# A change to a kernel

A Trainium2 kernel in raw Bass. Each change is traced through the code before it is run; then its result is given, and at the end why.

## The inputs

From the reference program:

~~~python
kernel_name = 'mk_macaron_d1_jaxref_r8_90f93d'
~~~

The reference program's inputs, by name, type and shape:

~~~text
L0_attn_input_sequence: float32 [4, 1024, 128]
L0_attn_Wk: float32 [128, 128]
L0_attn_bk: float32 [128]
L0_attn_gk: float32 [128]
L0_attn_betak: float32 [128]
L0_attn_Wq: float32 [128, 128]
L0_attn_bq: float32 [128]
L0_attn_gq: float32 [128]
L0_attn_betaq: float32 [128]
L0_attn_Wv: float32 [128, 128]
L0_attn_bv: float32 [128]
L0_attn_gv: float32 [128]
L0_attn_betav: float32 [128]
L0_ffn_wqkv: float32 [2, 128, 1536]
L0_ffn_q_scale: float32 [2, 64]
L0_ffn_k_scale: float32 [2, 64]
L0_ffn_wo: float32 [2, 512, 128]
L0_ffn_ln_g: float32 [2, 128]
L0_ffn_ln_b: float32 [2, 128]
L0_ffn_w1: float32 [2, 128, 682]
L0_ffn_b1: float32 [2, 682]
L0_ffn_w2: float32 [2, 341, 128]
L0_ffn_b2: float32 [2, 128]
~~~

## The kernel

This version passes the check below. Parts that the changes do not touch are left out, as marked.

~~~python
from contextlib import ExitStack
import numpy as np
import concourse.bass as bass
from concourse import mybir
ALU = mybir.AluOpType
ACT = mybir.ActivationFunctionType
AX = mybir.AxisListType.X
F32 = mybir.dt.float32
BF16 = mybir.dt.bfloat16
F32R = mybir.dt.float32r
P = 128
DIM = 128
HEADS = 8
DH = 64
WIN = 64
INNER = HEADS * DH
HID = DIM * 4 * 2 // 3
DEPTH = 2
SEQS = 4
SLEN = 1024
TILES = SLEN // P
ITERS = DEPTH * SEQS
NT = ITERS * TILES
PAIRS = HEADS // 2
CH = [(0, 128), (128, 128), (256, HID - 256)]
EPS = 1e-5
QK_SCALE = float(DH) ** 0.5
HALF = TILES // 2
TH, QKV, TQK, ATT, WO, FFN_IN = 1, 2, 4, 5, 6, 7
BURST = TILES + FFN_IN - 1
LAST = (ITERS - 1) * TILES + BURST
KQV, LN_OUT, LN_IN = 0, 3 * TILES, 4 * TILES
SLOTS = 5 * TILES
class Tile:
    def __init__(self, c, stack):
        self.c = c
        self.i = c % TILES
        self.first = stack * NT
    def count(self, back=0, every=1, unit=1):
        return ((self.c - back + self.first) // every + 1) * unit
    def loads(self):
        return self.c // TILES // SEQS + (self.first // NT * DEPTH + 1)
def need(eng, sem, count):
    if count > 0:
        eng.wait_ge(sem, count)
def pipeline(step, stack, after=None):
    def tile_of(g):
        def f(skew):
            c = g - skew
            return Tile(c, stack) if 0 <= c < NT else None
        return f
    def burst_of(g):
        if (g - BURST) % TILES or g < BURST:
            return None
        return (g - BURST) // TILES + stack * ITERS
# ... lines 56 to 59 left out
AHEAD = TILES + 1
DRAIN = NT + QKV
ROWS = SEQS * TILES
def row(g):
    return (g, *divmod(g, TILES)) if 0 <= g < ROWS else None
def prepared(g, j):
    s, r = divmod(g + AHEAD - j, TILES)
    return s if r == 0 and 1 <= s < SEQS else None
def build(nc, x_in, w_attn, b_attn, kq_gain, v_gain, wqkv, qk_gain, wo_in, ln_gb, w1_in, b1_in, w2_in,
          b2_in, rope_in, mask_in, ident_in, out):
    stream = nc.dram_tensor("stream", [DEPTH + 1, SEQS, SLEN + 1, DIM], F32, kind="Internal").ap()
    rope_d = nc.dram_tensor("rope_d", [DEPTH, P, TILES, 2, 2, DH], F32, kind="Internal").ap()
    qkv_d = nc.dram_tensor("qkv_d", [DEPTH, P, 2, 3 * INNER], F32, kind="Internal").ap()
    w1_d = nc.dram_tensor("w1_d", [DEPTH, P, 2, 2 * HID], F32, kind="Internal").ap()
    mid = nc.dram_tensor("mid", [SEQS, SLEN, DIM], F32, kind="Internal").ap()
    with ExitStack() as ctx:
        def sb(name, shape, dt=F32):
            return ctx.enter_context(nc.sbuf_tensor(name, shape, dt))
        def ps(name, cols):
            return ctx.enter_context(nc.psum_tensor(name, [P, cols], F32))
        def sem(name):
            return ctx.enter_context(nc.semaphore(name))
        def sems(name, n):
            return [sem(f"{name}{k}") for k in range(n)]
# ... lines 84 to 131 left out
        o_n = sb("o_n", [P, INNER])
        oT = sb("oT", [P, PAIRS, P])
# ... lines 134 to 157 left out
        QK = ps("QK", 1024)
        VB = ps("VB", 512)
        SC = ps("SC", 1024)
        TO = ps("TO", 1536)
        TT, OB = TO[:, 0:1024], TO[:, 1024:1536]
# ... lines 163 to 205 left out
        s_o = sem("s_o")
        s_rsum = sem("s_rsum")
        s_on = sem("s_on")
        s_to = sem("s_to")
        s_oT = sem("s_oT")
        s_y = sem("s_y")
# ... lines 212 to 222 left out
        s_w1 = sem("s_w1")
        s_gelu = sem("s_gelu")
        s_act2 = sem("s_act2")
        s_w2 = sem("s_w2")
        s_xn = sem("s_xn")
        s_st = sem("s_st")
        g_in = sems("g_in", SEQS)
# ... lines 230 to 296 left out
        def x_m(s):
            return x_mid if s else x_2b
        def y_n(s):
            return y_in if s else pT2
        def z_n(s):
            return z if s else z_0
        k_T = (rope_c[:], kT[:].rearrange("d c s k -> d (c s k)"))
        q_T = (rope_s[:], sq[:])
        v_n = (v_g[:], qT[:].rearrange("p b c t -> p (b c t)").rearrange("p (t c) -> p t c", c=DIM))
        x_o = (x_2, x_2b)
        def fr(ap):
            return ap.bitcast(F32R)
        def product(mm, dst, left, right):
            for k, (a, b) in enumerate(((0, 0), (0, 1), (1, 0))):
                last = mm(dst, fr(left(a)), fr(right(b)), start=(k == 0), stop=(k == 2))
            return last
        def flat(buf):
            return buf[:].rearrange("p t c -> p (t c)") if len(buf.shape) == 3 else buf[:]
        def tokens(buf):
            return buf[:] if len(buf.shape) == 3 else buf[:].rearrange("p (t c) -> p t c", t=TILES)
        def banks(k):
            src = TT if k % 2 == 0 else QK
            return src[:, 0:512], src[:, 512:1024]
        def summed():
            o = TO[:, 512:1536].rearrange("q (e x) -> q e x", e=2)[:, :, 0:PAIRS * (DH + 1)]
            return o.rearrange("q e (c d) -> q e c d", d=DH + 1)
        def qk(ap):
            return ap.rearrange("p (t h d) -> p t h d", t=2, d=DH)
        def rows(ap):
            return ap.rearrange("(t p) c -> p t c", p=P)
        def stack_done(eng, stack):
            eng.wait_ge(s_st, (stack + 1) * ITERS * 32 + 16)
        @block.sync
        def _(sp):
            for s in range(SEQS):
                sp.dma_start(arrived[s][:], rows(x_in[s])).then_inc(g_in[s], 16)
            for dst, src in ((rope_raw, rope_in.rearrange("p t a b d -> p (t a b d)")), (qkv_raw[0], wqkv[0]),
                             (qkv_raw[1], wqkv[1]), (ident[:], ident_in), (mask_f[:], mask_in),
                             (w_1raw, w1_in.rearrange("l c n -> c l n")),
                             (w_kqv[:], w_attn), (kq_gb[:], kq_gain), (ln_gb_sb[:], ln_gb),
# ... lines 337 to 341 left out
                             (gains[:, :, :, 1, 32:64], qk_gain[:, :, 0:32].partition_broadcast(P))):
                sp.dma_start(dst, src).then_inc(s_w, 16)
            sp.dma_start(b_1raw[:], b1_in).then_inc(s_w, 16)
            sp.wait_ge(s_zero, ZEROED)
            sp.dma_start(stream[:, :, 0, :].rearrange("l s c -> (l s) c"), zeros[0:(DEPTH + 1) * SEQS, :]).then_inc(s_st, 16)
            def store_tables(l):
                for part in range(2):
                    sp.dma_start(rope_d[l, :, part * HALF:part * HALF + HALF].rearrange("p t a b d -> p t (a b d)"),
                                 rope_of[l][part]).then_inc(s_tab, 16)
                    sp.dma_start(qkv_d[l, :, part], qkv_of[l][part]).then_inc(s_tab, 16)
                    sp.dma_start(w1_d[l, :, part], w1_of[l][part]).then_inc(s_tab, 16)
            def load_rope(l, i):
                sp.dma_start(rope[:, i], rope_d[l, :, i]).then_inc(s_rope[i], 16)
            def load_ffn(l, whole=True):
                if whole:
                    sp.dma_start(w_1[:], w1_d[l]).then_inc(s_ffnw, 16)
                sp.dma_start(b_1[:], b_1all[:, l]).then_inc(s_ffnw, 16)
                sp.dma_start(b_2[:], b_2all[:, l]).then_inc(s_ffnw, 16)
                for c, (at, n) in enumerate(CH):
                    sp.dma_start(w_2[0:n, c, :], w2_in[l, at:at + n, :]).then_inc(s_ffnw, 16)
            def load_qkv(l):
                sp.dma_start(w_qkv[:], qkv_d[l]).then_inc(s_qkvw, 16)
            def load_wo(l):
                sp.dma_start(w_o[:], wo_in[l].rearrange("(c p) n -> p c n", p=P)).then_inc(s_wow, 16)
            def loads(t, l, s):
                i, k = t.i, t.i % 4
                base = P * i
                sp.dma_start(x_att[:, i, :], stream[l, s, base + 1:base + 1 + P, :]).then_inc(s_x[i], 16)
                sp.dma_start(h[:, k, 0:64], stream[l, s, base + 1:base + 1 + P, 0:64]).then_inc(s_h[k], 16)
                sp.dma_start(h[:, k, 64:128], stream[l, s, base:base + P, 64:128]).then_inc(s_h[k], 16)
            def moves(tile):
                if t := tile(QKV):
                    a, k = t.i % 2, t.i
                    need(sp, s_vown, t.count())
                    sp.dma_start(v_prev[0:64, k, :], v_own[0:64, k, :]).then_inc(s_vlo[a], 16)
                    sp.dma_start(v_prev[64:128, (k + 1) % TILES, :], v_own[64:128, k, :]).then_inc(s_vup[a], 16)
                if t := tile(WO):
                    i, k = t.i, t.i % 4
                    need(sp, s_xm, t.count())
                    sp.dma_start(h2[:, k, 0:64], x_mid[:, i, 0:64]).then_inc(s_h2[k], 16)
                    sp.dma_start(h2[1:128, k, 64:128], x_mid[0:127, i, 64:128]).then_inc(s_h2[k], 16)
                    before = x_mid[127:128, i - 1, 64:128] if i else zeros[0:1, 0:64]
                    sp.dma_start(h2[0:1, k, 64:128], before).then_inc(s_h2[k], 16)
            def store(l, s, n):
                for half in range(2):
                    need(sp, s_xn, n * 2 + (half + 1))
                    a, b = half * HALF, (half + 1) * HALF
                    sp.dma_start(rows(stream[l + 1, s, 1 + a * P:1 + b * P, :]), x_new[:, a:b, :]).then_inc(s_st, 16)
            def stack(k):
                first = k * ITERS
                def iteration(n, at=(), after_burst=None):
                    l, s = divmod(n, SEQS)
                    for j in range(TILES):
                        def tile(skew):
                            c = n * TILES + j - skew
                            return Tile(c, k) if 0 <= c < NT else None
                        if j == 0 and l > 0:
                            need(sp, s_st, (first - 1 + n) * 32 + 16)
                        if j == 0 and l == 0 and k == 1:
                            sp.wait_ge(g_new[s], 16)
                        loads(tile(0), l, s)
# ... lines 403 to 405 left out
                        moves(tile)
                        if j == BURST - TILES and n:
                            lb, sb_ = divmod(n - 1, SEQS)
                            store(lb, sb_, n - 1 + first)
                            if after_burst:
                                after_burst()
                def wait_tile(s_, n, unit=1):
                    need(sp, s_, (n + k * NT + 1) * unit)
# ... lines 414 to 425 left out
                def last_of_attention():
                    attention_stores(SEQS - 1)
                    sp.wait_ge(g_o, ROWS)
                    for s in range(SEQS - 1):
                        sp.wait_ge(g_mid[s], 16)
                        sp.dma_start(tokens(kept[s]), rows(mid[s])).then_inc(g_fin[s], 16)
# ... lines 432 to 441 left out
                def rope_after(i):
                    def do():
                        wait_tile(s_rot, m + i)
                        load_rope(1, i)
                    return do
                iteration(SEQS - 1, [(i + 3, rope_after(i)) for i in range(TILES - 3)])
                def after_qkv():
                    wait_tile(s_v, m + TILES - 1)
                    load_qkv(1)
                def after_wo():
                    wait_tile(s_y, m + TILES - 1)
                    load_wo(1)
                iteration(SEQS, [(0, rope_after(5)), (1, rope_after(6)), (2, after_qkv), (2, rope_after(7)), (6, after_wo)],
                          lambda: load_ffn(1))
                for n in range(SEQS + 1, ITERS - 1):
                    iteration(n)
                def half_step_loads():
                    sp.dma_start(x_2b[:], rows(x_in[0])).then_inc(g_ld, 16)
                    sp.dma_start(v_g[:], rows(stream[DEPTH, 0, 1:, :])).then_inc(g_ld, 16)
                iteration(ITERS - 1, () if k else [(0, half_step_loads)])
                for g in range(NT, LAST + 1):
                    moves(lambda skew: Tile(g - skew, k) if 0 <= g - skew < NT else None)
                if k == 0:
                    sp.dma_start(x_att[:], rows(x_in[1])).then_inc(g_ld, 16)
                    sp.wait_ge(s_o, NT)
                    sp.dma_start(x_h1, rows(stream[DEPTH, 1, 1:, :])).then_inc(g_ld, 16)
                store(1, SEQS - 1, first + ITERS - 1)
            stack(0)
            stack_done(sp, 0)
            def attention_loads(s):
                sp.wait_ge(g_x1, s)
                sp.dma_start(x_att[:], rows(x_in[s])).then_inc(g_ld, 16)
                sp.dma_start(x_b2[:], rows(stream[DEPTH, s, 1:, :])).then_inc(g_ld, 16)
            def attention_stores(s):
                sp.wait_ge(g_x2, (s + 1) * TILES)
                sp.dma_start(rows(mid[s]), x_o[s % 2][:]).then_inc(g_mid[s], 16)
                sp.wait_ge(g_on, s + 1)
                sp.dma_start(rows(stream[0, s, 1:, :]), x_new[:]).then_inc(g_new[s], 16)
# ... lines 480 to 499 left out
        def _(pe):
            mm = nc.tensor.matmul
            def transpose(dst, src):
                return nc.tensor.transpose(dst, src, ident[:])
            pe.wait_ge(s_w, N_CONST)
            pe.wait_ge(s_cast, 2)
# ... lines 506 to 513 left out
            def probs_transposed(t, half):
                pe.wait_ge(s_p, t.count(unit=2) + (half - 1))
                for hd in range(4 * half, 4 * half + 4):
                    last = transpose(TT[:, hd * P:hd * P + P], probs[:, t.i % 2, hd, :])
                last.then_inc(s_tp, 1)
            def masked(t, bank):
                m = 1 if t.i == 0 else 0
                mm(SC[:, bank * 512:bank * 512 + 512], ident_b[:],
                   mask_b[:, m:m + 1, :].to_broadcast([P, 4, P]), start=True, stop=False,
                   skip_group_check=True)
            def scored(t):
                i, b = t.i, t.i % 2
                sc = SC[:, :].rearrange("q (e c s k) -> q e c s k", e=2, c=PAIRS, s=2)
                for c in range(PAIRS):
                    for w in range(2):
                        for e in range(2):
# ... lines 530 to 534 left out
                            else:
                                keys = kT[d, c, 2:0:-1, :] if b else kT[d, c, 0:4:3, :]
                            last = mm(sc[q, e, c, 0:keys.shape[1], :], qT[d, b, c, q], keys,
                                      start=False, stop=True, skip_group_check=True)
                last.then_inc(s_s, 1)
            def step(stack):
                def f(tile, burst, before):
                    if t := tile(TQK):
                        b = t.i % 2
                        pe.wait_ge(s_qr, t.count())
                        pe.wait_ge(s_kr, t.count())
                        if t2 := tile(QKV + 1):
                            pe.wait_ge(s_rot, t2.count())
                            pe.wait_ge(s_sq, t2.count())
                        for m, src in ((1, k_r), (0, q_r)):
                            for c in range(PAIRS):
                                last = transpose(QK[:, m * 512 + c * P:m * 512 + c * P + P], src[:, b, c * P:c * P + P])
                            last.then_inc(s_tqk, 1)
                    if t := tile(ATT):
                        probs_transposed(t, 0)
                    if t := tile(WO):
                        if t.i == 0:
                            pe.wait_ge(s_wow, t.loads() * 16)
                        pe.wait_ge(s_oT, t.count())
                        if before is not None:
                            pe.wait_ge(s_xn, before * 2 + 2)
                        for c in range(PAIRS):
                            last = mm(OB[:, 0:DIM], oT[:, c, :], w_o[:, c, :], start=(c == 0), stop=(c == PAIRS - 1))
                        last.then_inc(s_y, 1)
                    if t := tile(QKV):
                        i, b = t.i, t.i % 2
                        if i == 0:
                            pe.wait_ge(s_qkvw, t.loads() * 16 - 15)
                        pe.wait_ge(s_hl, t.count())
                        if t2 := tile(TQK):
                            pe.wait_ge(s_qT, t2.count())
                            pe.wait_ge(s_kT, t2.count())
                        else:
                            need(pe, s_rot, t.count(back=1))
                            need(pe, s_sq, t.count(back=1))
                        for m, signal in ((0, s_q), (1, s_k)):
                            product(mm, QK[:, m * 512:m * 512 + 512], lambda x: hT[:, b, x, :],
                                    lambda x: w_qkv[:, x, m * 512:m * 512 + 512]).then_inc(signal, 1)
                        if t2 := tile(FFN_IN + 1):
                            pe.wait_ge(s_h2l, t2.count())
                        if before is not None:
                            pe.wait_ge(s_xn, before * 2 + 1)
                        product(mm, VB[:], lambda x: hT[:, b, x, :], lambda x: w_qkv[:, x, 1024:1536]).then_inc(s_v, 1)
                    if t := tile(ATT):
                        b = t.i % 2
                        pe.wait_ge(s_vlo[b], t.count(every=2, unit=16))
                        if t.c > 0:
                            pe.wait_ge(s_vup[1 - b], t.count(back=1, every=2, unit=16))
                        need(pe, s_on, t.count(back=1))
                        probs_transposed(t, 1)
                    if t := tile(TQK):
# ... lines 591 to 595 left out
                        scored(t)
                    if t := tile(ATT):
                        b = t.i % 2
                        pe.wait_ge(s_pTa, t.count())
                        need(pe, s_xm, t.count(back=1))
                        for hd in range(HEADS):
                            for w, v in ((0, v_prev), (1, v_own)):
                                c, e = divmod(hd, 2)
                                last = mm(summed()[64 * w:64 * w + 64, e, c, :], pT[:, e * PAIRS + c, 64 * w:64 * w + 64],
                                          v[:, t.i, hd * (DH + 1):(hd + 1) * (DH + 1)], start=True, stop=True)
                        last.then_inc(s_o, 1)
                    if t := tile(TH):
                        pe.wait_ge(s_h[t.i % 4], t.count(every=4, unit=32))
                        need(pe, s_vown, t.count(back=1))
                        need(pe, s_hl, t.count(back=1))
                        transpose(VB[:, 0:P], h[:, t.i % 4, :]).then_inc(s_th, 1)
                    if t := tile(FFN_IN):
                        pe.wait_ge(s_h2n, t.count())
                        if t2 := tile(QKV):
                            pe.wait_ge(s_vown, t2.count())
                        else:
                            pe.wait_ge(s_h2l, t.count(back=1))
                        transpose(VB[:, P:2 * P], h2n[:, t.i % 2, :]).then_inc(s_th2, 1)
                    if t := tile(ATT):
                        pe.wait_ge(s_on, t.count())
                        for c in range(PAIRS):
                            last = transpose(OB[:, c * P:c * P + P], o_n[:, c * P:c * P + P])
                        last.then_inc(s_to, 1)
                    if burst is not None:
                        ffn(tile, burst)
                return f
            def ffn(tile, n):
                last_in = tile(FFN_IN)
                pe.wait_ge(s_ffnw, last_in.loads() * 96 - 15)
                def w1_pair(k):
                    half, c = divmod(k, 3)
                    at, m = CH[c]
                    a, g = banks(k)
                    if k >= 2:
                        pe.wait_ge(s_act2, n * 6 + (k - 1))
                    if k == 1 and n == ITERS - 1:
                        pe.wait_ge(g_z, TILES)
                    if k == 1 and (t := tile(QKV)):
                        pe.wait_ge(s_rot, t.count())
                        pe.wait_ge(s_sq, t.count())
                    if k == 3:
                        pe.wait_ge(s_h2l, last_in.count())
                    for dst, col in ((g, HID + at), (a, at)):
                        product(mm, dst[0:m], lambda x: w_1[:, x, col:col + m],
                                lambda x: h2T[:, x, half * 512:half * 512 + 512]).then_inc(s_w1, 1)
                def w2_half(half):
                    dst = VB if half == 0 else OB
                    pe.wait_ge(s_act2, n * 6 + (3 * half + 3))
                    if half == 0:
                        if t := tile(TH):
                            pe.wait_ge(s_hl, t.count())
                    elif t := tile(ATT):
                        pe.wait_ge(s_oT, t.count())
                    for q in range(HALF):
                        for c, (at, m) in enumerate(CH):
                            last = mm(dst[:, q * DIM:q * DIM + DIM], act2[0:m, half, c, q * P:q * P + P],
                                      w_2[0:m, c, :], start=(c == 0), stop=(c == 2))
                    last.then_inc(s_w2, 1)
                for k in range(6):
                    w1_pair(k)
                w2_half(0)
                w2_half(1)
            def projected(s, i):
                if i == 0:
                    pe.wait_ge(g_yT, s * 2 + 2)
                else:
                    pe.wait_ge(g_z, s * TILES + i)
                mm(VB[:, 0:384], y_T[:, i * P:i * P + P],
                   w_kqv[:, :, :].rearrange("p a b -> p (a b)"), start=True, stop=True).then_inc(g_pr, 1)
            def y_turned(s, half):
                if half == 0:
                    pe.wait_ge(g_yn, s + 1)
                    need(pe, g_kT, s * 4)
                else:
                    pe.wait_ge(g_yT, s * 2 + 1)
                for i in range(HALF):
                    last = transpose(VB[:, i * P:i * P + P], y_in[:, half * HALF + i, :])
                last.then_inc(g_ty, 1)
            def z_turned(s, m, half):
                n = 2 * m + half
                if half == 0:
                    pe.wait_ge(g_zn, s * 2 + (m + 1))
                if n:
                    pe.wait_ge(g_kT, s * 4 + n)
                else:
                    pe.wait_ge(g_z, s * TILES + TILES)
                for i in range(HALF):
                    last = transpose(VB[:, i * P:i * P + P], z[:, half * HALF + i, m * DIM:m * DIM + DIM])
                last.then_inc(g_tk, 1)
            def after(g):
# ... lines 691 to 697 left out
                if g == DRAIN + 3:
                    for i in range(TILES):
                        if i < 4:
                            pe.wait_ge(g_yT, 2)
                        else:
                            pe.wait_ge(g_z, i - 3)
                        dst = QK if i % 4 >= 2 else SC
                        mm(dst[:, i % 2 * 512:i % 2 * 512 + 384], y_T[:, i * P:i * P + P],
                           w_kqv[:, :, :].rearrange("p a b -> p (a b)"), start=True, stop=True).then_inc(g_pr, 1)
                if g == DRAIN + 5:
                    for m, dst in ((0, SC), (1, QK)):
                        pe.wait_ge(g_zn, m + 1)
                        for half in range(2):
# ... lines 711 to 714 left out
            pipeline(step(0), 0, after)
            pe.wait_ge(s_xn, ITERS * 2)
            for g in range(-1, ROWS + 2):
                if t := row(g):
                    g, s, i = t
                    dst = QK if g % 2 else SC
                    if i == 0:
                        pe.wait_ge(g_kT, s * 4 + 4)
# ... lines 723 to 739 left out
                if t := row(g - 1):
# ... lines 741 to 743 left out
                    for m in range(TILES):
                        last = transpose(TT[:, m * P:m * P + P], probs[:, k % 2, m, :])
                    last.then_inc(g_tp, 1)
                if (s := prepared(g, 3)) is not None:
# ... lines 748 to 750 left out
                if t := row(g - 2):
# ... lines 752 to 754 left out
                    if i == 0:
                        pe.wait_ge(g_vg, s * 2 + 2)
                    src = pT2 if k % 2 else pT
                    for m in range(TILES):
                        last = mm(OB[:, 0:DIM], src[:, m, :], v_n[s % 2][:, m, :], start=(m == 0), stop=(m == TILES - 1))
# ... lines 760 to 775 left out
        def _(dve):
# ... lines 777 to 783 left out
            def stats(tile, slot):
                return v.bn_stats(st_g[:, slot, :], tile)
            def stats_fence(signal, n):
                dve.wait_ge(signal, n * 2 - 1)
                v.tensor_copy(fence[:], zeros[:, 0:1]).then_inc(signal, 1)
            def aggregate(slot):
                for k in range(slot, slot + TILES):
                    last = v.bn_aggr(mv_g[:, k, :], st_g[:, k, :])
                return last
            def normalise(dst, src, slot):
                for k in range(TILES):
                    m = slot + k
                    last = v.tensor_scalar(dst[:, k, :], src[:, k, :], mv_g[:, m, 0:1], rs_g[:, m:m + 1],
                                           ALU.subtract, ALU.mult)
                return last
# ... lines 799 to 812 left out
            def rotation(l, i, n):
                at = i % HALF
                return v.tensor_tensor(rope_of[l][i // HALF][:, at:at + n], rope_raw.rearrange("p (t m) -> p t m", t=TILES)[:, i:i + n],
                                       gains[:, l].rearrange("p a b d -> p (a b d)").unsqueeze(1).to_broadcast([P, n, 4 * DH]),
                                       ALU.mult)
# ... lines 818 to 838 left out
            def shifted_in(s, i):
# ... lines 840 to 850 left out
                else:
                    src = (QK if i % 4 >= 2 else SC)[:, i % 2 * 512:i % 2 * 512 + 512]
                v.tensor_tensor(z_n(s)[:, i, :], src[:, 0:384], b_kqv[:], ALU.add).then_inc(g_z, 1)
            def z_stats(s, i):
                dve.wait_ge(g_z, s * TILES + (i + 1))
                for m in range(3):
                    last = stats(z_n(s)[:, i, m * DIM:m * DIM + DIM], KQV + m * TILES + i)
                if i == TILES - 1:
                    last.then_inc(g_stk, 1)
            def z_moments(s):
                stats_fence(g_stk, s + 1)
                need(dve, g_rsk, s * 4)
                need(dve, g_nbv, s)
                for m in range(3):
                    aggregate(KQV + m * TILES).then_inc(g_mvk, 1)
            def z_normalised(s, m):
                dve.wait_ge(g_rsk, s * 4 + (2 * m + 2))
                zz = z_n(s)[:, :, m * DIM:m * DIM + DIM]
                normalise(zz, zz, KQV + m * TILES).then_inc(g_zn, 1)
            def y_normalised(s):
                dve.wait_ge(g_rsi, s * 2 + 2)
                if s >= 2:
                    dve.wait_ge(g_ty, s * 2)
                    dve.wait_ge(g_xy, s)
                normalise(y_n(s), x_m(s), LN_IN).then_inc(g_yn, 1)
            def joined(s):
                dve.wait_ge(g_ld, s * 32 + 32)
                need(dve, g_xy, s)
                v.scalar_tensor_tensor(out=flat(x_m(s)), in0=(flat(v_g), x_h1.rearrange("p t c -> p (t c)"), flat(x_b2), flat(x_b2))[s], scalar=0.5, in1=flat(x_att if s else x_2b),
                                       op0=ALU.mult, op1=ALU.add).then_inc(g_x1, 1)
            def joined_stats(s, tiles):
                dve.wait_ge(g_x1, s + 1)
                for k in tiles:
                    last = stats(x_m(s)[:, k, :], LN_IN + k)
                return last
            def joined_moments(s, last):
                last.then_inc(g_sti, 1)
                stats_fence(g_sti, s + 1)
                need(dve, g_rsi, s * 2)
                aggregate(LN_IN).then_inc(g_mvi, 1)
            def input_stage(s):
                joined(s)
                joined_moments(s, joined_stats(s, range(TILES)))
# ... lines 894 to 910 left out
            def highest(t, half):
                dve.wait_ge(s_s, t.count())
                v.tensor_reduce(top[:, t.i % 2, 4 * half:4 * half + 4],
                                SC[:, half * 512:half * 512 + 512].rearrange("q (h k) -> q h k", h=4),
                                AX, ALU.max).then_inc(s_mx, 1)
            def shifted(t, half):
                hd = slice(4 * half, 4 * half + 4)
                dve.wait_ge(s_mx, t.count(unit=2) + (half - 1))
                v.scalar_tensor_tensor(out=shift[:, t.i % 2, hd], in0=top[:, t.i % 2, hd], scalar=-1.0,
                                       in1=qgain[:, t.i % 2, :].rearrange("p (c e) -> p e c", e=2)[:, half], op0=ALU.mult, op1=ALU.mult).then_inc(s_sh, 1)
            def clipped(t):
                b = t.i % 2
                dve.wait_ge(s_n2, t.count())
                v.tensor_scalar(clip2[:, b, 8:16], norm2[:, b, 8:16], 1e-24, None, ALU.max).then_inc(s_cl, 1)
                need(dve, s_qg, t.count(back=2))
                v.tensor_scalar(clip2[:, b, 0:8], norm2[:, b, 0:8], 1e-24, QK_SCALE ** -2,
                                ALU.max, ALU.mult).then_inc(s_cl, 1)
            def step(tile, burst, before):
                if before is not None:
                    for half in range(2):
                        dve.wait_ge(s_w2, before * 2 + (half + 1))
                        if half == 0:
                            if before == ITERS:
                                dve.wait_ge(g_new[SEQS - 1], 16)
                            dve.wait_ge(s_xb2, tile(FFN_IN + 1).count())
                            dve.wait_ge(s_st, before * 32 + 16)
                        src = (VB if half == 0 else OB)[:, :].rearrange("p (t c) -> p t c", t=HALF)
                        v.tensor_tensor(x_new[:, half * HALF:half * HALF + HALF, :], src,
                                        x_b2[:, half * HALF:half * HALF + HALF, :], ALU.add).then_inc(s_xn, 1)
                if t := tile(QKV + 1):
                    clipped(t)
# ... lines 942 to 945 left out
                if t := tile(WO):
                    i = t.i
                    dve.wait_ge(s_y, t.count())
                    dve.wait_ge(s_x[i], t.count(every=TILES, unit=16))
                    need(dve, s_xb2, t.count(back=2))
                    v.tensor_tensor(x_mid[:, i, :], OB[:, 0:DIM], x_att[:, i, :], ALU.add).then_inc(s_xm, 1)
                if t := tile(FFN_IN):
                    dve.wait_ge(s_st2, t.count())
# ... lines 954 to 981 left out
                if t := tile(ATT):
# ... lines 983 to 987 left out
                    v.tensor_tensor(o_n[:].rearrange("q (c e d) -> q e c d", c=PAIRS, e=2), summed()[:, :, :, 0:DH],
                                    rsums[:, b, :].rearrange("q (e c) -> q e c", e=2).unsqueeze(3).to_broadcast([P, 2, PAIRS, DH]),
                                    ALU.mult).then_inc(s_on, 1)
                if t := tile(TQK):
                    highest(t, 1)
# ... lines 993 to 1013 left out
                if burst is not None:
                    n = burst
                    for k in range(6):
                        if n == ITERS - 1:
                            z_stats(0, k + 1)
                        half, c = divmod(k, 3)
# ... lines 1020 to 1028 left out
            for g in range(-1, ROWS + 3):
# ... lines 1030 to 1045 left out
                if t := row(g):
                    g, s, i = t
                    b = g % 2
                    dve.wait_ge(g_s, g + 1)
                    v.tensor_reduce(nm_g[:, b:b + 1], (QK if b else SC)[:, :], AX, ALU.max, negate=True).then_inc(g_nm, 1)
                if (s := prepared(g, 1)) is not None:
                    y_normalised(s)
# ... lines 1053 to 1073 left out
                if t := row(g - 2):
# ... lines 1075 to 1078 left out
                    if i == 0:
                        dve.wait_ge(g_xy, s + 1)
                    v.scalar_tensor_tensor(out=x_o[s % 2][:, i, :], in0=OB[:, 0:DIM], scalar=rl_g[:, b:b + 1],
                                           in1=x_o[s % 2][:, i, :], op0=ALU.mult, op1=ALU.add).then_inc(g_x2, 1)
                    dve.wait_ge(g_x2, k + 1)
# ... lines 1084 to 1097 left out
        def _(act):
            def copy(dst, src):
                return nc.scalar.activation(dst, src, ACT.Copy)
            def exponentials(t, half):
                b = t.i % 2
                act.wait_ge(s_sh, t.count(unit=2) + (half - 1))
                for hd in range(4 * half, 4 * half + 4):
                    last = nc.scalar.activation(probs[:, b, hd, :], SC[:, hd * P:hd * P + P], ACT.Exp,
                                                bias=shift[:, b, hd:hd + 1], scale=qgain[:, b, hd % 4 * 2 + half:hd % 4 * 2 + half + 1])
                last.then_inc(s_p, 1)
            def step(tile, burst, before):
                if t := tile(TQK):
                    b = t.i % 2
                    act.wait_ge(s_tqk, t.count(unit=2) - 1)
                    need(act, s_s, t.count(back=1))
                    copy(kT[:, :, 2 * b:2 * b + 2, :].rearrange("d c s k -> d c (s k)"),
                         QK[:, 512:1024].rearrange("d (c t) -> d c t", c=PAIRS)).then_inc(s_kT, 1)
                    act.wait_ge(s_tqk, t.count(unit=2))
                    copy(qT[:, b], QK[:, 0:512].rearrange("d (c t) -> d c t", c=PAIRS)).then_inc(s_qT, 1)
                if t := tile(ATT):
                    exponentials(t, 1)
                if t := tile(QKV):
                    b = t.i % 2
                    act.wait_ge(s_v, t.count())
                    need(act, s_o, t.count(back=TILES - 1))
                    if t.c >= 2:
                        act.wait_ge(s_vlo[b], t.count(back=2, every=2, unit=16))
                        act.wait_ge(s_vup[b], t.count(back=2, every=2, unit=16))
                    copy(v_own[:, t.i, :].rearrange("p (h d) -> p h d", h=HEADS)[:, :, 0:DH],
                         VB[:].rearrange("p (h d) -> p h d", h=HEADS)).then_inc(s_vown, 1)
                if t := tile(ATT):
                    need(act, s_o, t.count(back=1))
                    act.wait_ge(s_tp, t.count(unit=2))
                    copy(pT[:], TT[:].rearrange("k (h q) -> k h q", h=HEADS)).then_inc(s_pTa, 1)
                if t := tile(QKV):
                    need(act, s_n2, t.count(back=1))
                    act.wait_ge(s_rot, t.count())
                    nc.scalar.activation(sq[:], QK[:], ACT.Square).then_inc(s_sq, 1)
                if t := tile(TQK):
                    need(act, s_tp, t.count(back=2, unit=2))
                    exponentials(t, 0)
                if t := tile(TH):
                    act.wait_ge(s_th, t.count())
                    if t2 := tile(FFN_IN):
                        act.wait_ge(s_th2, t2.count())
                    need(act, s_v, t.count(back=2))
                    copy(fr(hT[:, t.i % 2, 0, :]), VB[:, 0:P]).then_inc(s_hT, 1)
                if t := tile(FFN_IN):
                    act.wait_ge(s_th2, t.count())
                    copy(fr(h2T[:, 0, t.i * P:t.i * P + P]), VB[:, P:2 * P]).then_inc(s_h2T, 1)
                if t := tile(ATT):
                    act.wait_ge(s_to, t.count())
                    need(act, s_y, t.count(back=1))
                    copy(oT[:], OB[:].rearrange("d (c t) -> d c t", c=PAIRS)).then_inc(s_oT, 1)
                if burst is not None:
                    n = burst
                    for k in range(6):
                        c = k % 3
                        m = CH[c][1]
                        act.wait_ge(s_w1, n * 12 + (2 * k + 1))
                        if k >= 2:
                            act.wait_ge(s_act2, n * 6 + (k - 1))
                        nc.scalar.activation(gelu[0:m, k % 2, :], banks(k)[1][0:m], ACT.Gelu,
                                             bias=b_1[0:m, 3 + c:4 + c]).then_inc(s_gelu, 1)
            act.wait_ge(s_w, N_CONST)
            for l in (1, 0):
                copy(fr(qkv_of[l][0]), qkv_raw[l]).then_inc(s_hi, 1)
                act.wait_ge(s_fold, 1)
                copy(fr(w1_of[l][0]), w_1ln[:, l, :]).then_inc(s_hi, 1)
            act.wait_ge(s_tab, 6 * 16)
            act.wait_ge(s_zero, ZEROED)
            act.wait_ge(s_vone, 1)
            def normalise(dst, src, slot):
                for k in range(TILES):
                    n = slot + k
                    last = nc.scalar.activation(dst[:, k, :], src[:, k, :], ACT.Identity,
                                                bias=nb_g[:, n:n + 1], scale=rs_g[:, n:n + 1])
                return last
            def y_moved(s, half):
                act.wait_ge(g_ty, s * 2 + (half + 1))
                if half == 0:
                    need(act, g_pr, s * TILES)
                src = VB[:] if s else SC[:, half * 512:half * 512 + 512]
                copy(y_T[:, half * 512:half * 512 + 512], src).then_inc(g_yT, 1)
            def z_moved(s, m, half):
                act.wait_ge(g_tk, s * 4 + (2 * m + half + 1))
                src = VB[:] if s else (QK if m else SC)[:, half * 512:half * 512 + 512]
                nc.scalar.activation((q_T if m else k_T)[s % 2][:, half * 512:half * 512 + 512], src, ACT.Identity,
                                     bias=kq_gb[:, 2 * m + 1:2 * m + 2], scale=kq_gb[:, 2 * m:2 * m + 1]).then_inc(g_kT, 1)
            def v_normalised(s):
                act.wait_ge(g_nbv, s + 1)
                zz = z_n(s)[:, :, 2 * DIM:3 * DIM]
                normalise(zz, zz, KQV + 2 * TILES).then_inc(g_vn, 1)
            def out_normalised(s):
                act.wait_ge(g_nbo, s + 1)
                if s:
                    act.wait_ge(g_new[s - 1], 16)
                else:
                    stack_done(act, 0)
                normalise(x_new, x_o[s % 2], LN_OUT).then_inc(g_on, 1)
            def after(g):
                if g == DRAIN + 2:
                    y_moved(0, 0)
                    y_moved(0, 1)
                if g == DRAIN + 5:
                    for m in range(2):
                        z_moved(0, m, 0)
                        z_moved(0, m, 1)
                    v_normalised(0)
            pipeline(step, 0, after)
            for g in range(-1, ROWS + 1):
# ... lines 1209 to 1216 left out
                if t := row(g):
# ... lines 1218 to 1221 left out
                    need(act, g_rl, g - 1)
                    nc.scalar.activation(probs[:, b].rearrange("p a b -> p (a b)"), (QK if b else SC)[:], ACT.Exp,
                                         bias=nm_g[:, b:b + 1], accum_out=sm_g[:, b:b + 1]).then_inc(g_p, 1)
                if (s := prepared(g, 7)) is not None:
                    z_moved(s, 0, 1)
                if t := row(g - 1):
# ... lines 1228 to 1230 left out
                    if k == 1:
                        act.wait_ge(g_xy, 1)
                    copy((pT2 if k % 2 else pT)[:], TT[:].rearrange("k (h q) -> k h q", h=TILES)).then_inc(g_pT, 1)
                if (s := prepared(g, 7)) is not None:
                    v_normalised(s)
                if (t := row(g - 5)) and t[2] == TILES - 1:
                    out_normalised(t[1])
            def after_attention(g):
                if g == 3:
                    out_normalised(SEQS - 1)
# ... lines 1241 to 1243 left out
        def _(pool):
            g = nc.gpsimd
            pool.wait_ge(s_zero, ZEROED)
            def rstd(slot, lot):
                own = slice(slot, slot + TILES)
                pool.wait_ge(g_mv, lot)
                g.tensor_tensor(ve_g[:, own], mv_g[:, own, 1], epsilon[:, 0:TILES], ALU.add).then_inc(g_ve, 1)
                pool.wait_ge(g_ve, lot)
                g.tensor_tensor(rs_g[:, own], ve_g[:, own], mhalf[:, 0:TILES], ALU.pow).then_inc(g_rs, 1)
# ... lines 1253 to 1257 left out
            last.then_inc(s_fold, 1)
            def step(tile, burst, before):
                if t := tile(FFN_IN):
                    i, b = t.i, t.i % 2
# ... lines 1262 to 1291 left out
            def rstd_of(slot, n, moments, lot, inverse):
                own = slice(slot, slot + TILES)
                pool.wait_ge(moments, n)
                g.tensor_tensor(ve_g[:, own], mv_g[:, own, 1], epsilon[:, 0:TILES], ALU.add).then_inc(inverse, 1)
                pool.wait_ge(inverse, 2 * lot - 1)
                g.tensor_tensor(rs_g[:, own], ve_g[:, own], mhalf[:, 0:TILES], ALU.pow).then_inc(inverse, 1)
            def rstd_and_shift(slot, n, moments, lot, inverse, shift):
                own = slice(slot, slot + TILES)
                pool.wait_ge(moments, n)
                g_ = nc.gpsimd
                g_.tensor_tensor(ve_g[:, own], mv_g[:, own, 1], epsilon[:, 0:TILES], ALU.add)
                g_.tensor_tensor(mn_g[:, own], mv_g[:, own, 0], minus[:], ALU.mult).then_inc(inverse, 1)
                pool.wait_ge(inverse, 2 * lot - 1)
                g_.tensor_tensor(rs_g[:, own], ve_g[:, own], mhalf[:, 0:TILES], ALU.pow).then_inc(inverse, 1)
                pool.wait_ge(inverse, 2 * lot)
                g_.tensor_tensor(nb_g[:, own], mn_g[:, own], rs_g[:, own], ALU.mult).then_inc(shift, 1)
            def kqv_rstd(s):
                need(pool, g_zn, s * 2)
                need(pool, g_vn, s)
                for m in range(2):
                    rstd_of(KQV + m * TILES, s * 3 + m + 1, g_mvk, s * 2 + m + 1, g_rsk)
                rstd_and_shift(KQV + 2 * TILES, s * 3 + 3, g_mvk, s + 1, g_rsv, g_nbv)
            def residual(s):
                if s >= 2:
                    pool.wait_ge(g_on, s - 1)
                    pool.wait_ge(g_mid[s - 2], 16)
                g.tensor_tensor(flat(x_o[s % 2]), flat(x_m(s)), y_n(s).rearrange("p t c -> p (t c)") if s else flat(pT2), ALU.add).then_inc(g_xy, 1)
            def values(s):
                pool.wait_ge(g_vn, s + 1)
                if s >= 2:
                    pool.wait_ge(g_o, (s - 1) * TILES)
                vz = z_n(s)[:, :, 2 * DIM:3 * DIM]
                scaled = k_r[:].rearrange("p a (t c) -> p (a t) c", c=DIM)
                g.tensor_tensor(scaled, vz, v_gb[:, 0:1, :].to_broadcast([P, TILES, DIM]), ALU.mult).then_inc(g_vg, 1)
                pool.wait_ge(g_vg, s * 2 + 1)
                g.tensor_tensor(v_n[s % 2], scaled, v_gb[:, 1:2, :].to_broadcast([P, TILES, DIM]), ALU.add).then_inc(g_vg, 1)
            def after(g):
                if g == DRAIN + 1:
                    rstd_of(LN_IN, 1, g_mvi, 1, g_rsi)
                if g == DRAIN + 2:
                    pool.wait_ge(g_yn, 1)
                    residual(0)
                if g == DRAIN + 4:
                    kqv_rstd(0)
# ... lines 1336 to 1353 left out
ZEROED = 6
N_CONST = 16 * 16
# ... lines 1356 to 1380 left out
    return (np.ascontiguousarray(rope), np.ascontiguousarray(mask), np.eye(P, dtype=f))
def kernel(**inputs):
# ... lines 1383 to 1385 left out
    A, L = "L0_attn_", "L0_ffn_"
# ... lines 1387 to 1405 left out
    args = [nc.dram_tensor(k, v.shape, mybir.dt.from_np(v.dtype), kind="ExternalInput").ap() for k, v in arrays.items()]
    out = nc.dram_tensor("out", [SEQS, SLEN, DIM], F32, kind="ExternalOutput").ap()
# ... lines 1408 to 1411 left out
~~~

## The check

Each version is built for the chip and then run in the instruction-level simulator with its race detector on. The run must end, and the outputs must be finite and agree with the reference within bounds. A version can fail by a data race, a semaphore race, a deadlock, NaN or inf, wrong values, a read of memory that it has not written, or a refusal by the build. The simulator fills memory that was never written with NaN and refuses most reads of bytes that still belong to an earlier tile.

## Change 1, to the kernel above

~~~diff
--- before.py
+++ after.py
@@ -315,7 +315,7 @@
         def tokens(buf):
             return buf[:] if len(buf.shape) == 3 else buf[:].rearrange("p (t c) -> p t c", t=TILES)
         def banks(k):
-            src = TT if k % 2 == 0 else QK
+            src = QK if k % 2 == 0 else TT
             return src[:, 0:512], src[:, 512:1024]
         def summed():
             o = TO[:, 512:1536].rearrange("q (e x) -> q e x", e=2)[:, :, 0:PAIRS * (DH + 1)]
@@ -550,14 +550,19 @@
                             for c in range(PAIRS):
                                 last = transpose(QK[:, m * 512 + c * P:m * 512 + c * P + P], src[:, b, c * P:c * P + P])
                             last.then_inc(s_tqk, 1)
+                    if t := tile(WO):
+                        pe.wait_ge(s_on, t.count())
+                        if before is not None:
+                            pe.wait_ge(s_xn, before * 2 + 2)
+                        for c in range(PAIRS):
+                            last = transpose(OB[:, c * P:c * P + P], o_n[:, c * P:c * P + P])
+                        last.then_inc(s_to, 1)
                     if t := tile(ATT):
                         probs_transposed(t, 0)
                     if t := tile(WO):
                         if t.i == 0:
                             pe.wait_ge(s_wow, t.loads() * 16)
                         pe.wait_ge(s_oT, t.count())
-                        if before is not None:
-                            pe.wait_ge(s_xn, before * 2 + 2)
                         for c in range(PAIRS):
                             last = mm(OB[:, 0:DIM], oT[:, c, :], w_o[:, c, :], start=(c == 0), stop=(c == PAIRS - 1))
                         last.then_inc(s_y, 1)
@@ -616,11 +621,6 @@
                         else:
                             pe.wait_ge(s_h2l, t.count(back=1))
                         transpose(VB[:, P:2 * P], h2n[:, t.i % 2, :]).then_inc(s_th2, 1)
-                    if t := tile(ATT):
-                        pe.wait_ge(s_on, t.count())
-                        for c in range(PAIRS):
-                            last = transpose(OB[:, c * P:c * P + P], o_n[:, c * P:c * P + P])
-                        last.then_inc(s_to, 1)
                     if burst is not None:
                         ffn(tile, burst)
                 return f
@@ -633,9 +633,11 @@
                     a, g = banks(k)
                     if k >= 2:
                         pe.wait_ge(s_act2, n * 6 + (k - 1))
-                    if k == 1 and n == ITERS - 1:
+                    if k == 1 and (t := tile(ATT)):
+                        pe.wait_ge(s_on, t.count())
+                    if k == 0 and n == ITERS - 1:
                         pe.wait_ge(g_z, TILES)
-                    if k == 1 and (t := tile(QKV)):
+                    if k == 0 and (t := tile(QKV)):
                         pe.wait_ge(s_rot, t.count())
                         pe.wait_ge(s_sq, t.count())
                     if k == 3:
@@ -650,7 +652,7 @@
                         if t := tile(TH):
                             pe.wait_ge(s_hl, t.count())
                     elif t := tile(ATT):
-                        pe.wait_ge(s_oT, t.count())
+                        pe.wait_ge(s_on, t.count())
                     for q in range(HALF):
                         for c, (at, m) in enumerate(CH):
                             last = mm(dst[:, q * DIM:q * DIM + DIM], act2[0:m, half, c, q * P:q * P + P],
@@ -1114,6 +1116,10 @@
                          QK[:, 512:1024].rearrange("d (c t) -> d c t", c=PAIRS)).then_inc(s_kT, 1)
                     act.wait_ge(s_tqk, t.count(unit=2))
                     copy(qT[:, b], QK[:, 0:512].rearrange("d (c t) -> d c t", c=PAIRS)).then_inc(s_qT, 1)
+                if t := tile(WO):
+                    act.wait_ge(s_to, t.count())
+                    need(act, s_y, t.count(back=1))
+                    copy(oT[:], OB[:].rearrange("d (c t) -> d c t", c=PAIRS)).then_inc(s_oT, 1)
                 if t := tile(ATT):
                     exponentials(t, 1)
                 if t := tile(QKV):
@@ -1145,10 +1151,6 @@
                 if t := tile(FFN_IN):
                     act.wait_ge(s_th2, t.count())
                     copy(fr(h2T[:, 0, t.i * P:t.i * P + P]), VB[:, P:2 * P]).then_inc(s_h2T, 1)
-                if t := tile(ATT):
-                    act.wait_ge(s_to, t.count())
-                    need(act, s_y, t.count(back=1))
-                    copy(oT[:], OB[:].rearrange("d (c t) -> d c t", c=PAIRS)).then_inc(s_oT, 1)
                 if burst is not None:
                     n = burst
                     for k in range(6):
~~~

### Trace

1. The hunks in order:
- `banks(k)`: even k moves from TT (TO banks 0 and 1) to QK, odd k from QK to TT.
- PE step: the `o_n` to `OB` transposes, with `s_to`, go in before `probs_transposed(t, 0)`, keyed on `tile(WO)`. The `s_xn` wait moves up to them.
- PE step: the old `tile(ATT)` transpose block goes, with its `s_on` wait.
- `w1_pair`: k=1 gains an `s_on` wait for `tile(ATT)`; the `g_z`, `s_rot` and `s_sq` waits move from k=1 to k=0.
- `w2_half(1)`: `s_oT` becomes `s_on`.
- ACT step: the `oT` copy with `s_to`, `s_y` and `s_oT` moves from the end (ATT) to just after the TQK copies (WO).

2. Index of the moved transpose. ATT=5 and WO=6, so tile c had its transpose at g=c+5 and now has it at g=c+6. First trip: c=0 at g=6. Last: c=63 at g=69, inside LAST = 56+14 = 70. `s_to` and `s_oT` each still rise once per tile in tile order, and every `t.count()` still names the same tile (stack 0, c=9: 10).

3. Does something overwrite `o_n` before the later read? DVE writes `o_n` for c+1 from `summed()`, which needs the AV product of c+1. PE issues that product at g=c+6, behind the transposes of c. The Trainium skill (TensorE page) states that MATMULs start and complete in program order, so `s_o` for c+1 follows the reads of `o_n(c)`. The exact DVE wait is in lines 983-987, left out, but those instructions consume that product. The single buffer holds.

4. OB, bank 2, in a middle trip, g=20 (WO c=14, ATT c=15). Earlier contents: y of c=13, then the AV sums of c=14, e=1. The AV at g=19 waits `need(pe, s_xm, t.count(back=1))`, which is 14, so y(13) had been read. The transposes wait `s_on` 15, so the sums of c=14 have been read. The y product waits `s_oT` 15, so ACT has finished reading OB. The AV of c=15 waits `s_xm` 15, so DVE has read y(14). Every pair in bank 2 is ordered.

5. OB after a burst, g=14 then 15. `w2_half(1)` writes OB at g=14, where ATT is c=9 and the bank holds sums e=1. The new `pe.wait_ge(s_on, t.count())` waits 10, the read of exactly those sums. The old `s_oT` was needed because transposes lay in OB; now none do. At g=15 WO is c=9: `s_xn` must reach 0*2+2 = 2, so DVE has read both w2 halves before OB is overwritten. Moving that wait below the transposes would have been fatal; here it sits above them.

6. `oT` is single too. ACT writes `oT(c)` after `need(act, s_y, t.count(back=1))`, so the product reading `oT(c-1)` is done. PE reads `oT(c)` after `s_oT`.

7. Does w1 k=0 in QK meet unread data? At g=14 QK holds raw q and k of QKV tile c=12, read by the rotation and by `nc.scalar.activation(sq[:], QK[:], ACT.Square)`. The k=0 waits `s_rot` 13 and `s_sq` 13 cover them. The TQK transposes earlier in that step were consumed by copies waited as `s_qT` and `s_kT` before the QKV products. Ordered.

8. Last burst of stack 0, g=70, n=7: QKV is c=68, none. At g=69 `after` put projections into QK for i%4>=2. `pe.wait_ge(g_z, TILES)` now stands at k=0 and covers all eight additions. In stack 1, n=15, no projections come in the pipeline; the last QK contents are the tile 63 transposes of g=67, whose copies feed `scored` of that tile. The waits on `s_qT` and `s_kT` there lie in partly left-out lines.

9. Could the earlier `g_z` wait hang? DVE must add tile 7 before it needs w1 k=0. The printed DVE burst shows only `z_stats(0, k + 1)`, which waits on `g_z` itself. The DVE `after` body is left out. The old k=1 wait shows all eight additions come before act2 of k=1; the printed lines show no addition inside the burst loop.

10. Could the `s_rot` wait at k=0 hang? ACT runs `act.wait_ge(s_rot, t.count())` before its burst gelu of k=0, so DVE already had to rotate before act2 of k=0. PE waiting for it at k=0 adds no cycle.

11. w1 k=1 in TT: bank 0 and bank 1 held transposed probabilities, read by the `pT` copy (PE waited `s_pTa` before AV). Bank 1 then held sums e=0. With the transpose block gone, its `s_on` wait is gone too; k=1 restores it: `if k == 1 and (t := tile(ATT))`, 10 at g=14. Burst k=0 no longer touches TO. At g=70 ATT is c=65, none, but the WO of c=63 at g=69 waited `s_on`. DVE issues `s_on` before its burst, so no cycle.

12. Alternation: k=2 in QK waits `s_act2` 1 (k=0 consumed), k=3 in TT waits 2, k=4 waits 3, k=5 waits 4. Gelu reads `banks(k)[1]` through the same helper. DVE's operand is in left-out lines 1020-1028. `w2_half(1)` waits `s_act2` 6, so QK (k=4) and TT (k=5) are both free before g=15 writes QK and TT.

13. Deadlock from the new ACT order, g=15. ACT: kT and qT copies, then `s_to` 10, then `exponentials(t, 1)`. PE reaches `s_to` after the TQK transposes, `s_on` 10 from step 14, and `s_xn` 2. DVE produces `s_xn` at the head of its step from `s_w2`, `s_xb2` of `tile(FFN_IN + 1)`, and `s_st` 16; none needs ACT's step 15 work by the printed lines. PE then needs `s_p` half 0, issued by ACT at step 14, and `s_oT`, which ACT supplies directly. In an ordinary step the chain is `s_tqk`, `s_to`, `s_oT`, `s_y`, `s_xm`, with each producer ahead of its consumer.

14. First trip: WO c=0 at g=6; `need` for `s_y` is 0 and skipped; `s_on` 1 came from g=5. At g=5 there is no transpose and AV of c=0 waits nothing in OB. At g=71 there is no WO, as before, and PE later waits `s_xn` ITERS*2.

15. Late reuse near the drain: `o_n(63)` is now read at g=69 rather than 68. The printed drain writes name `y_T`, QK, SC, z and VB; `o_n` is its own `sb` tensor. Any alias of it would be in left-out lines, and none is printed. TT, OB and `oT` are not touched by the printed drain code before g=70.

16. Weighing: each removed wait has a counterpart for the new occupant of the bank. The riskiest new access is w1 k=1 over the AV sums in bank 1, closed by the new `s_on` wait at k=1; next is the transpose over w2 output in OB, closed by `s_xn` at `before * 2 + 2`. Residual doubt lies in the omitted DVE and pool lines. The forecast is a pass.

Verdict before the run: it passes the check (chance of passing: 88 in 100).

### Result

The version passed the check.

## Why change 1 passed

A near version failed with a data race:

~~~text
PsumBankConflict: PSUM bank conflict (core 0): DVE READ(TO) and the earlier PE WRITE(TO) both use PSUM bank 6, partitions 0-31, and nothing orders them: the earlier instruction is PE instruction #752 and engine DVE is only synchronized with PE instructions through #747.
Prior Instruction I-2607 :  PE Matmult out=[dt.float32@TO_set+512:[[1536, 128], [1, 512]]] in=[dt.float32r@h2T_set:[[2048, 128], [1, 512]], dt.float32r@w_1_set+1023:[[1364, 128], [1, 128]]] start_tensor_calc=False stop_tensor_calc=True tile_size=(128, 128) tile_position=(0, 0)  update:S[s_w1]++1
[cut]
~~~

From that version to this one:

~~~diff
--- before.py
+++ after.py
@@ -316,5 +316,5 @@
             return buf[:] if len(buf.shape) == 3 else buf[:].rearrange("p (t c) -> p t c", t=TILES)
         def banks(k):
-            src = TT if k % 2 == 0 else QK
+            src = QK if k % 2 == 0 else TT
             return src[:, 0:512], src[:, 512:1024]
         def summed():
@@ -634,7 +634,9 @@
                     if k >= 2:
                         pe.wait_ge(s_act2, n * 6 + (k - 1))
-                    if k == 1 and n == ITERS - 1:
+                    if k == 1 and (t := tile(ATT)):
+                        pe.wait_ge(s_on, t.count())
+                    if k == 0 and n == ITERS - 1:
                         pe.wait_ge(g_z, TILES)
-                    if k == 1 and (t := tile(QKV)):
+                    if k == 0 and (t := tile(QKV)):
                         pe.wait_ge(s_rot, t.count())
                         pe.wait_ge(s_sq, t.count())
~~~

Removing the `o_n` transposes from `tile(ATT)` also removes `pe.wait_ge(s_on, t.count())`, which stood ahead of the burst. DVE may then still be reading `summed()`, the columns `TO[:, 512:1536]`, when `ffn` starts. At g=14 the ATT tile is c=9.

In the near version `banks(0)` is still TT. The printed PE instruction writes `TO_set+512`, the second half of TT. Its weight offset 1023 is 682+341, the `x`=1 row of the gate column `HID + at` with at=0, so it is the last k=0 gate product. The checker names it PE #752, while DVE is synchronized with PE only through #747. The DVE read is likely the `o_n` multiplication; its instruction is cut off.

The passing version sends k=0 to QK by `src = QK if k % 2 == 0 else TT`. It makes k=1, now the first TT write, wait `s_on` 10 through `if k == 1 and (t := tile(ATT))`. The `g_z`, `s_rot` and `s_sq` waits follow QK to k=0. In the kernel before the change, the transposes' `s_on` wait gave this protection.

The deciding rule is the PSUM page's: TensorE and VectorE must not access one bank and quadrant together. The message applies it to bank 6, partitions 0-31.

On a chip. No chip run of this version is shown, and a pass in the simulator leaves that open.

The trace in hindsight. The forecast was right. Step 11 decided it: burst k=0 leaves TO, and k=1 takes over the lost `s_on` wait. Step 15 is false in "the printed drain writes name `y_T`, QK, SC, z and VB": for s=0 `z_n` gives `z_0` and the printed sources are SC and QK, not z and VB. The printed code also writes `pT2`, `rope_c` and `rope_s`. Steps 3, 8, 9, 12 and 15 leaned on left-out lines. The pass settles, for the simulated run, the hang doubts of steps 9, 10 and 13 and the alias doubt of step 15.

To carry over. When a PE block is moved out from between a bank's reader and its next writer, find which wait inside that block protected the bank. Check that the first remaining write to each bank the wait protected still has that wait, and that waits tied to a swapped bank move with it.
